# A change to a kernel

A Trainium2 kernel in raw Bass. Each change is traced through the code before it is run; then its result is given, and at the end why.

## The kernel

This version passes the check below. Parts that the changes do not touch are left out, as marked.

~~~python
from contextlib import ExitStack
import concourse.bass as bass
from concourse import mybir
F32 = mybir.dt.float32
I32 = mybir.dt.int32
U32 = mybir.dt.uint32
ALU = mybir.AluOpType
ACT = mybir.ActivationFunctionType
AX = mybir.AxisListType
P = 128
BIG = 1e30
TINY = 1e-30
EPS = 1e-5
def decoder_layer(nc, x, xT, ctx_rows_d, ctx_cols_d, wqkvT_d, bqkv_d, projT_d, projb_d, gamma_d, beta_d, wq_d,
                  keysT_d, table_d, out_d):
    NB, S2, C = ctx_rows_d.shape
    T = x.shape[0] // NB
    NT = T // P
    CC = C // P
    HS = wqkvT_d.shape[1] // 3
    NHEAD = C // HS
    TILES = x.shape[0] // P
    KD, NPH, NK = keysT_d.shape
    NH = NPH // 2
    K = 8
    NE, W2 = table_d.shape
    NG = 4
    RG = (S2 + NG - 1) // NG
    RP = NG * RG
    W = T + 1
    assert NB == P // NG and C == T == 2 * P and W2 == 2 * C and NK == 64 and KD == P and NH == 8
    ctx = ExitStack()
    with ctx:
        def sb(name, shape, dt=F32):
            return ctx.enter_context(nc.sbuf_tensor(name, shape, dt))
        def sem(name):
            return ctx.enter_context(nc.semaphore(name))
        x1_d = nc.dram_tensor("x1_scratch", (x.shape[0], C), F32, kind="Internal").ap()
        x2_d = nc.dram_tensor("x2_scratch", (x.shape[0], C), F32, kind="Internal").ap()
        dist_d = nc.dram_tensor("dist_scratch", (NB, RP * T), F32, kind="Internal").ap()
        bank = [ctx.enter_context(nc.psum_tensor(f"bank{i}", [P, 512], F32)) for i in range(8)]
        ident = sb("ident", [P, P])
        iota_i = sb("iota_i", [P, T], I32)
        iota = sb("iota", [P, T])
        iota8 = sb("iota8", [P, K])
        causal = sb("causal", [P, NT, P])
        ones = sb("ones", [P, RP])
        fold = sb("fold", [P, NB])
        GAP = 32
        wqkv = sb("wqkv", [P, CC, 2 * GAP + HS])
        bias = sb("bias", [2 * GAP + HS, 1])
        proj = sb("proj", [P, C])
        gamma = sb("gamma", [P, CC])
        beta = sb("beta", [P, CC])
        keymap = sb("keymap", [P, CC, NPH * NK])
        bn = sb("bn", [P, CC, NB, 6])
        bn_mv = sb("bn_mv", [P, CC, 2])
        bn_scale = sb("bn_scale", [P, CC])
        bn_shift = sb("bn_shift", [P, CC])
        bn_tmp = sb("bn_tmp", [P, CC])
        eps_col = sb("eps_col", [P, 1])
# ... lines 62 to 116 left out
        pool_rests, dve_rests, act_rests = sem("pool_rests"), sem("dve_rests"), sem("act_rests")
# ... lines 118 to 126 left out
        x2T_ready = sem("x2T_ready")
        score_mm = sem("score_mm")
        scores_read = sem("scores_read")
        sel_ready = sem("sel_ready")
        place_ready = sem("place_ready")
        gate_ready = sem("gate_ready")
        valsT_mm = sem("valsT_mm")
        valsT_ready = sem("valsT_ready")
        hot_ready = sem("hot_ready")
        gated_ready = sem("gated_ready")
        a_mm = sem("a_mm")
        coef_ready = sem("coef_ready")
        h_mm = sem("h_mm")
        gel_ready = sem("gel_ready")
        out_mm = sem("out_mm")
        sum3_done = sem("sum3_done")
        var3_ready = sem("var3_ready")
        std3_ready = sem("std3_ready")
        y_ready = sem("y_ready")
        y_out = [sem(f"y_out{i}") for i in range(2)]
        early = ctx.enter_context(ExitStack())
        ctx_rows = early.enter_context(nc.sbuf_tensor("ctx_rows", [S2, NB, C], F32))
        ctx_norm = early.enter_context(nc.sbuf_tensor("ctx_norm", [RP, NB], F32))
        def rest(eng, spare):
            eng.sem_inc(spare, 1)
        def later(b, n):
            return not (isinstance(b, int) and b < n)
        def pipeline(eng, stages, peel, unroll=2, total=NB):
            def step(i, par):
                for stage, lag in stages:
                    if lag is None:
                        stage()
                        continue
                    b = i - lag
                    if not isinstance(b, int) or 0 <= b < total:
                        stage(b, (par + lag) % 2)
# ... lines 163 to 169 left out
        def dmas(b, par):
            return 8 * (b - par) + 16
        with ExitStack() as st:
            def sa(name, shape, dt=F32):
                return st.enter_context(nc.sbuf_tensor(name, shape, dt))
# ... lines 175 to 207 left out
            def _(sp):
                def one(ap, b):
                    return ap[bass.ds(b, 1)].rearrange("a p t c -> (a p) t c")
# ... lines 211 to 226 left out
                def load_x(b, par):
                    if later(b, 2):
                        sp.wait_ge(sum_done, b - 1)
                    sp.dma_start(x_sb[:, par], one(xb, b)).then_inc(x_in[par], 16)
                def store_x1(b, par):
                    sp.wait_ge(x1_ready, b + 1)
                    sp.dma_start(one(x1b, b), x1_sb[:, par]).then_inc(x1_out[par], 16)
                def store_dist(b, par):
                    sp.wait_ge(root_ready, b + 1)
                    sp.dma_start(dist_d[bass.ds(b, 1)].rearrange("a (i j) -> (a i) j", i=RP),
                                 dist_sb[:, par]).then_inc(dist_out[par], 16)
                for part in range(3):
                    of = slice(HS * part, HS * (part + 1))
                    at = slice(GAP * part, GAP * part + HS)
                    sp.dma_start(wqkv[:, :, at], wqkvT_d[:, of].rearrange("(k p) d -> p k d", k=CC)).then_inc(w_in, 16)
                    sp.dma_start(bias[at, :], bqkv_d[of]).then_inc(w_in, 16)
                pipeline(sp, [(load_xT, 0), (load_x, 5), (store_x1, 7), (store_dist, 10)], 12)
                for par in range(2):
# ... lines 245 to 270 left out
                def squares(b, par):
                    pool.wait_ge(x1T_ready, b + 1)
                    pool.tensor_tensor(x1sq[:, :, :], x1T[:, par], x1T[:, par], ALU.mult)
                    pool.drain()
                    if later(b, 2):
                        pool.wait_ge(dist_mm, b - 1)
                    pool.tensor_tensor(x1sum[:, par, :], x1sq[:, 0, :], x1sq[:, 1, :], ALU.add).then_inc(sq_ready, 1)
                    pool.drain()
                pipeline(pool, [(squares, 0)], 2)
            @block.tensor
            def _(pe):
                def qkv(b, par):
                    pe.wait_ge(xT_in[par], dmas(b, par))
                    if later(b, 1):
                        pe.wait_ge(vT_ready, b)
                    for c in range(CC):
                        mm = pe.matmul(ps_qkv, wqkv[:, c, :], xT_sb[:, par, c, :], start=(c == 0), stop=(c == CC - 1))
                    mm.then_inc(qkv_mm, 1)
                def turn_v(b, par):
                    pe.wait_ge(vT_ready, b + 1)
                    if later(b, 1):
                        pe.wait_ge(v_ready, b)
                    for t in range(NT):
                        mm = pe.transpose(ps_v[:, t, :], vT[:, par, t * P:(t + 1) * P], ident[:, :])
                    mm.then_inc(v_mm, 1)
                def wei(b, par):
                    pe.wait_ge(qk_ready, b + 1)
                    if later(b, 1):
                        pe.wait_ge(weio_ready, b)
                    pe.matmul(ps_wei[:, 0, :], kT[:, par, P:T], qT[:, par, P:T], start=True, stop=True)
                    pe.matmul(ps_wei[:, 1:3, :].rearrange("p k t -> p (k t)"), kT[:, par, 0:P], qT[:, par, :],
                              start=True, stop=True).then_inc(wei_mm, 1)
                def head(b, par):
                    pe.wait_ge(v_ready, b + 1)
                    pe.wait_ge(weid_ready, b + 1)
                    pe.wait_ge(weio_ready, b + 1)
                    if later(b, 1):
                        pe.wait_ge(head_ready, b)
                    pe.matmul(ps_head, v_sb[:, par, 0, :], weiT[:, par, 1:3, :].rearrange("p k t -> p (k t)"),
                              start=True, stop=False)
                    pe.matmul(ps_head[:, P:T], v_sb[:, par, 1, :], weiT[:, par, 0, :], start=False, stop=True)\
                        .then_inc(head_mm, 1)
                def attn(b, par):
                    pe.wait_ge(head_ready, b + 1)
                    if not later(b, 1):
                        pe.wait_ge(setup_v, 1)
                    if later(b, 1):
                        pe.wait_ge(sum_done, b)
                    for t in range(NT):
                        mm = pe.matmul(ps_attn[:, t, :], headT[:, par, t * P:(t + 1) * P], proj[:, :],
                                       start=True, stop=True)
                    mm.then_inc(attn_mm, 1)
                def turn_x1(b, par):
                    pe.wait_ge(x1_ready, b + 1)
                    if later(b, 1):
                        pe.wait_ge(x1T_ready, b)
                    for c in range(CC):
                        for t in range(NT):
                            mm = pe.transpose(ps_x1T[:, c, t * P:(t + 1) * P], x1_sb[:, par, t, c * P:(c + 1) * P],
                                              ident[:, :])
                    mm.then_inc(x1T_mm, 1)
                def dist(b, par):
                    pe.wait_ge(ctxm2_ready, b + 1)
                    pe.wait_ge(x1T_ready, b + 1)
                    if later(b, 1):
                        pe.wait_ge(dist_ready, b)
                    for c in range(CC):
                        pe.matmul(ps_dist, ctxm2[:, par, c, :], x1T[:, par, c, :], start=(c == 0), stop=False)
                    pe.wait_ge(sq_ready, b + 1)
                    pe.matmul(ps_dist, ones[:, :], x1sum[:, par, :], start=False, stop=True).then_inc(dist_mm, 1)
# ... lines 341 to 356 left out
                def wei_off(b, par):
                    act.wait_ge(weid_ready, b + 1)
                    act.wait_ge(wei_mm, b + 1)
                    if later(b, 2):
                        act.wait_ge(head_mm, b - 1)
                    act.activation(weiT[:, par, 2, :], ps_wei[:, 2, :], ACT.Copy).then_inc(weio_ready, 1)
                def x1_cols(b, par):
                    act.wait_ge(x1T_mm, b + 1)
                    if later(b, 2):
                        act.wait_ge(dist_mm, b - 1)
                        act.wait_ge(sq_ready, b - 1)
                    act.activation(x1T[:, par], ps_x1T[:, :, :], ACT.Copy).then_inc(x1T_ready, 1)
                def ctx_scale(b, par):
                    if not later(b, 1):
                        for part in ctx_in:
                            act.wait_ge(part, 32)
                    if later(b, 2):
                        act.wait_ge(dist_mm, b - 1)
                    rest(act, act_rests)
                    act.activation(ctxm2[:, par, :, 0:S2],
                                   ctx_cols[:, :, bass.ds(b, 1), :].rearrange("p k a s -> p k (a s)"),
                                   ACT.Copy, scale=-2.0).then_inc(ctxm2_ready, 1)
                def head(b, par):
                    act.wait_ge(head_mm, b + 1)
                    if later(b, 2):
                        act.wait_ge(attn_mm, b - 1)
                    act.activation(headT[0:HS, par, :], ps_head[0:HS], ACT.Copy).then_inc(head_ready, 1)
                def std(b, par):
                    act.wait_ge(var_ready, b + 1)
                    act.activation(sd1[:, par, :], mv1[:, par, :, 1], ACT.Sqrt, bias=eps_col[:, :])\
                        .then_inc(std_ready, 1)
                def root(b, par):
                    act.wait_ge(dist_ready, b + 1)
                    act.activation(dist_sb[:, par, :], dist_sb[:, par, :], ACT.Sqrt).then_inc(root_ready, 1)
# ... lines 391 to 395 left out
                def v(b, par):
                    dve.wait_ge(v_mm, b + 1)
                    if later(b, 2):
                        dve.wait_ge(head_mm, b - 1)
                    dve.tensor_copy(v_sb[:, par, :, 0:HS], ps_v[:, :, 0:HS]).then_inc(v_ready, 1)
                def wei_diag(b, par):
                    dve.wait_ge(wei_mm, b + 1)
                    if later(b, 2):
                        dve.wait_ge(head_mm, b - 1)
                    dve.tensor_tensor(weiT[:, par, 0:2, :], ps_wei[:, 0:2, :], causal[:, :, :], ALU.mult)\
                        .then_inc(weid_ready, 1)
                def dist(b, par):
                    dve.wait_ge(dist_mm, b + 1)
                    if later(b, 2):
                        dve.wait_ge(dist_out[par], dmas(b, par) - 16)
                    dve.tensor_scalar(dist_sb[:, par, :], ps_dist, ctx_norm[:, bass.ds(b, 1)], TINY, ALU.add, ALU.max)\
                        .then_inc(dist_ready, 1)
                def residual(b, par):
                    dve.wait_ge(attn_mm, b + 1)
                    dve.wait_ge(x_in[par], dmas(b, par))
                    dve.tensor_tensor(y1[:, par], ps_attn, x_sb[:, par], ALU.add).then_inc(sum_done, 1)
                def recip(b, par):
                    dve.wait_ge(std_ready, b + 1)
                    dve.reciprocal(rs1[:, par, :], sd1[:, par, :])
                def settle():
                    dve.drain()
                def stats(b, par):
                    for t in range(NT):
                        dve.bn_stats(out=st1[:, par, t, :], in_=y1[:, par, t, :])
                def aggr(b, par):
                    for t in range(NT):
                        last = dve.bn_aggr(out=mv1[:, par, t, :], in_=st1[:, par, t, :])
                    last.then_inc(var_ready, 1)
                def scale(b, par):
                    if later(b, 2):
                        dve.wait_ge(x1_out[par], dmas(b, par) - 16)
                        dve.wait_ge(x1T_mm, b - 1)
                    for t in range(NT):
                        last = dve.tensor_scalar(x1_sb[:, par, t, :], y1[:, par, t, :], mv1[:, par, t, 0:1],
                                                 rs1[:, par, t:t + 1], ALU.subtract, ALU.mult)
                    last.then_inc(x1_ready, 1)
                def norms(b, par):
                    if isinstance(b, int) and b < NB // 8:
                        dve.wait_ge(ctx_in[b], 32)
                        for k in range(8 * b, 8 * b + 8):
                            dve.tensor_tensor_reduce(out=sq_scr[:, k % 8, :], in0=ctx_rows[:, k, :],
                                                     in1=ctx_rows[:, k, :], scale=1.0, scalar=0.0, op0=ALU.mult,
                                                     op1=ALU.add, accum_out=ctx_norm[0:S2, k:k + 1])
                def setup(b, par):
                    if not later(b, 1):
                        dve.wait_ge(p_in, 64)
                        dve.tensor_reduce(proj[0:HS, :], projT[:, :].rearrange("d (c h) -> d c h", h=NHEAD), AX.X,
                                          ALU.add).then_inc(setup_v, 1)
                        dve.tensor_copy(iota[:, :], iota_i[:, :])
                        dve.tensor_copy(iota8[:, :], iota_i[:, 0:K])
                        dve.tensor_reduce(fold[:, :], ident[:, :].rearrange("p (g b) -> p b g", g=NG), AX.X, ALU.add)
# ... lines 452 to 454 left out
        with ExitStack() as st:
            def sw(name, shape, dt=F32):
                return st.enter_context(nc.sbuf_tensor(name, shape, dt))
# ... lines 458 to 493 left out
                def one(ap, b):
                    return ap[bass.ds(b, 1)].rearrange("a p t c -> (a p) t c")
                def load(b, par):
                    if later(b, 2):
                        sp.wait_ge(sum2_done, b - 1)
                    sp.dma_start(x1_sb[:, par], one(x1b, b)).then_inc(x1_in[par], 16)
                def store(b, par):
                    sp.wait_ge(x2_ready, b + 1)
                    sp.dma_start(one(x2b, b), x2_sb[:, par]).then_inc(x2_out[par], 16)
# ... lines 503 to 524 left out
            def _(act):
# ... lines 526 to 533 left out
                def ramps(b, par):
                    if later(b, 2):
                        act.wait_ge(mask_ready, b - 1)
                    rest(act, act_rests)
                    act.activation(ramp[:, par, :], iota[0:S2, :], ACT.Relu, scale=4.0,
                                   bias=bounds[0:S2, 0, bass.ds(b, 1)]).then_inc(ramp_ready, 1)
                def std(b, par):
                    act.wait_ge(var2_ready, b + 1)
                    act.activation(sd2[:, par, :], mv2[:, par, :, 1], ACT.Sqrt, bias=eps_col[:, :])\
                        .then_inc(std2_ready, 1)
                def norm(b, par):
                    act.wait_ge(shift2_ready, b + 1)
                    if later(b, 2):
                        act.wait_ge(x2_out[par], dmas(b, par) - 16)
                        act.wait_ge(x2T_mm, b - 1)
                    for t in range(NT):
                        last = act.activation(x2_sb[:, par, t, :], y2[:, par, t, :], ACT.Identity,
                                              scale=rs2[:, par, t:t + 1], bias=nb2[:, par, t:t + 1])
                    last.then_inc(x2_ready, 1)
                pipeline(act, [(norm, 4), (ramps, 0), (std, 3)], 6)
                act.wait_ge(bnvar_ready, 1)
                act.activation(bn_tmp[:, :], bn_mv[:, :, 1], ACT.Sqrt, bias=eps_col[:, :]).then_inc(bnstd_ready, 1)
            @block.tensor
            def _(pe):
                pe.wait_ge(wq_in, 32)
                for c in range(CC):
                    for g in range(NPH):
                        mm = pe.matmul(ps_key[2 * c + g // NH][:, (g % NH) * NK:(g % NH + 1) * NK],
                                       wq_rows[:, g, c * P:(c + 1) * P], keysT[:, g, :], start=True, stop=True)
                mm.then_inc(keymap_mm, 1)
                pe.wait_ge(path_done, 1)
                for a in range(2):
                    mm = pe.matmul(ps_bounds[:, a, :], lo_hi[:, a, :], fold[:, :], start=True, stop=True)
                mm.then_inc(bounds_mm, 1)
                def warp(b, par):
                    pe.wait_ge(mask_ready, b + 1)
                    if later(b, 2):
                        pe.wait_ge(sum2_done, b - 1)
                    for t in range(NT):
                        mm = pe.matmul(ps_warp[par][:, t, :], mask[:, par, t * P:(t + 1) * P],
                                       ctx_rows[:, bass.ds(b, 1), :].rearrange("s a c -> s (a c)"),
                                       start=True, stop=True)
                    mm.then_inc(warp_mm, 1)
                def turn(b, par):
                    pe.wait_ge(x2_ready, b + 1)
                    if later(b, 2):
                        pe.wait_ge(bn_done, b - 1)
                    for c in range(CC):
                        for t in range(NT):
                            mm = pe.transpose(ps_x2T[par][:, c, t * P:(t + 1) * P],
                                              x2_sb[:, par, t, c * P:(c + 1) * P], ident[:, :])
                    mm.then_inc(x2T_mm, 1)
                pe.wait_ge(keymap_done, 1)
                pipeline(pe, [(turn, 4), (warp, 1)], 6)
            @block.vector
            def _(dve):
                dve.wait_ge(table_init, 1)
                for g in range(NG):
# ... lines 592 to 597 left out
                    def row(w, t):
                        dve.tensor_tensor(best[q, bass.ds(t, T)], acc[q, bass.ds(w + 1, T)], acc[q, bass.ds(w, T)],
                                          ALU.min)
                        dve.drain()
                        dve.tensor_tensor_scan(acc[q, bass.ds(w + W + 1, T)], best[q, bass.ds(t, T)],
                                               cost[q, bass.ds(t, T)], BIG, ALU.min, ALU.add)
                        dve.drain()
                    U = 10
# ... lines 606 to 629 left out
                def climb(q, r, t, par):
                    dve.scalar_tensor_tensor(out=picked[q, par, :], in0=iota[q, :], scalar=path[q, bass.ds(r + 1, 1)],
                                             in1=best[q, bass.ds(t, T)], op0=ALU.is_le, op1=ALU.mult,
                                             accum_out=path[q, bass.ds(r, 1)])
                    dve.drain()
                for g in range(NG - 1, -1, -1):
# ... lines 636 to 641 left out
                    U = 10
# ... lines 643 to 657 left out
                def masks(b, par):
                    dve.wait_ge(ramp_ready, b + 1)
                    if later(b, 2):
                        dve.wait_ge(warp_mm, b - 1)
                    dve.scalar_tensor_tensor(out=mask[:, par, :], in0=iota[0:S2, :],
                                             scalar=bounds[0:S2, 1, bass.ds(b, 1)], in1=ramp[:, par, :],
                                             op0=ALU.is_le, op1=ALU.min).then_inc(mask_ready, 1)
                def add(b, par):
                    dve.wait_ge(warp_mm, b + 1)
                    dve.wait_ge(x1_in[par], dmas(b, par))
                    if later(b, 2):
                        dve.wait_ge(x2_ready, b - 1)
                    dve.tensor_tensor(y2[:, par], ps_warp[par], x1_sb[:, par], ALU.add).then_inc(sum2_done, 1)
                def stats(b, par):
                    for t in range(NT):
                        dve.bn_stats(out=st2[:, par, t, :], in_=y2[:, par, t, :])
                def aggr(b, par):
                    for t in range(NT):
                        last = dve.bn_aggr(out=mv2[:, par, t, :], in_=st2[:, par, t, :])
                    last.then_inc(var2_ready, 1)
                def recip(b, par):
                    dve.wait_ge(std2_ready, b + 1)
                    dve.reciprocal(rs2[:, par, :], sd2[:, par, :])
                def shift(b, par):
                    dve.scalar_tensor_tensor(out=nb2[:, par, :], in0=mv2[:, par, :, 0], scalar=-1.0,
                                             in1=rs2[:, par, :], op0=ALU.mult, op1=ALU.mult)\
                        .then_inc(shift2_ready, 1)
                def chan_stats(b, par):
                    dve.wait_ge(x2T_mm, b + 1)
                    for c in range(CC):
                        last = dve.bn_stats(out=bn[:, c, bass.ds(b, 1), :].rearrange("p a s -> p (a s)"),
                                            in_=ps_x2T[par][:, c, :])
                    last.then_inc(bn_done, 1)
                def settle():
                    dve.drain()
# ... lines 693 to 695 left out
                for c in range(CC):
                    last = dve.bn_aggr(out=bn_mv[:, c, :], in_=bn[:, c, :, :].rearrange("p b s -> p (b s)"))
                last.then_inc(bnvar_ready, 1)
                dve.wait_ge(bnstd_ready, 1)
                dve.reciprocal(bn_scale[:, :], bn_tmp[:, :])
# ... lines 701 to 706 left out
        early.close()
        with ExitStack() as st:
            def se(name, shape, dt=F32):
                return st.enter_context(nc.sbuf_tensor(name, shape, dt))
            HK = NH * K
            GROUPS = TILES // 2
            NQ = 16
            TQ = P // NQ
            CL = 32
            BUFS = 4
            dnT = se("dnT", [P, CC, CL, P])
            up = se("up", [P, CL, C])
            gelh = se("gelh", [P, 2, CL, 2, P])
            hot_hi = se("hot_hi", [P, BUFS, TQ, P])
            hot_lo = se("hot_lo", [P, BUFS, TQ, 2 * CL])
            offs = se("offs", [P, 2 * CL])
            x2_res = se("x2_res", [P, 2, 2, C])
            x2T = se("x2T", [P, CC, 2, P])
            xnT = se("xnT", [P, CC, 2, P])
            top = se("top", [P, 2, NH, K])
            top_i = se("top_i", [P, 2, NH, K], U32)
            pair = se("pair", [P, NH, K, K])
            sel = se("sel", [P, NH, K])
            sel_i = se("sel_i", [P, NH, K], U32)
# ... lines 731 to 752 left out
            rows_d = table_d[0:P * CL].rearrange("(e c) w -> e c w", c=CL)
            def groups(eng, step):
                for g in range(2):
                    step(g, g)
                with eng.Fori(1, GROUPS // 2 - 1) as j:
                    for par in range(2):
                        step(2 * j + par, par)
                for g in range(GROUPS - 2, GROUPS):
                    step(g, g % 2)
            def within(g, n):
                return not isinstance(g, int) or g + n < GROUPS
            block = st.enter_context(nc.Block())
            @block.sync
            def _(sp):
                def one(ap, g):
                    return ap[bass.ds(g, 1)].rearrange("g p a c -> (g p) a c")
                def store(g, par):
                    sp.wait_ge(y_ready, g + 1)
                    sp.dma_start(one(outg, g), yo[:, par]).then_inc(y_out[par], 16)
                def load_res(g, par):
                    if later(g, 2):
                        sp.wait_ge(sum3_done, g - 1)
                    sp.dma_start(x2_res[:, par], one(x2g, g)).then_inc(res_in[par], 16)
                def load_tile(g, par):
                    sp.wait_ge(xT_mm, g - 1)
                    sp.dma_start(x2_tile[:, par], one(x2g, g)).then_inc(x2_in[par], 16)
# ... lines 779 to 783 left out
                def step(g, par):
                    if within(g, 2):
                        load_tile(g + 2, par)
                    if later(g, 1):
                        store(g - 1, 1 - par)
                    if within(g, 1):
                        load_res(g + 1, 1 - par)
                groups(sp, step)
                store(GROUPS - 1, 1)
                for par in range(2):
                    sp.wait_ge(y_out[par], 16 * GROUPS // 2)
            @block.gpsimd
            def _(pool):
                def gated(g, par, q):
                    pool.wait_ge(hot_ready, g * NQ + (q + 1))
                    rest(pool, pool_rests)
                    pool.tensor_tensor(hot_lo[:, q % BUFS], hot_lo[:, q % BUFS],
                                       valsT[:, par, 2, TQ * q:TQ * (q + 1), None].to_broadcast([P, TQ, 2 * CL]),
                                       ALU.mult).then_inc(gated_ready, 1)
                def step(g, par):
                    for q in range(NQ):
                        gated(g, par, q)
                groups(pool, step)
            @block.tensor
            def _(pe):
                def turn(g, par):
                    pe.wait_ge(x2_in[par], 8 * (g - par) + 16)
                    if later(g, 1):
                        pe.wait_ge(valsT_ready, g)
                        pe.wait_ge(x2T_ready, g)
                        pe.wait_ge(xn_ready, g)
                    for k in range(CC):
                        for a in range(2):
                            mm = pe.transpose(ps_xT[:, k, a, :], x2_tile[:, par, a, k * P:(k + 1) * P], ident[:, :])
                    mm.then_inc(xT_mm, 1)
                def score(g, a):
                    pe.wait_ge(xn_ready, g + 1)
                    if later(g, 1) or a:
                        pe.wait_ge(scores_read, 2 * g + a)
                    for p in range(2):
                        for k in range(CC):
                            mm = pe.matmul(ps_score[p][:, :], xnT[:, k, a, :], keymap[:, k, p * NH * NK:(p + 1) * NH * NK],
                                           start=(k == 0), stop=(k == CC - 1))
                    mm.then_inc(score_mm, 1)
                def turn_vals(g):
                    pe.wait_ge(place_ready, 2 * (g + 1))
                    pe.wait_ge(gate_ready, 2 * (g + 1))
                    pe.wait_ge(x2T_ready, g + 1)
                    pe.wait_ge(xn_ready, g + 1)
                    for v in range(3):
                        mm = pe.transpose(ps_vals[:, v, :], vals[:, v, :, :].rearrange("p a n -> p (a n)"), ident[:, :])
                    mm.then_inc(valsT_mm, 1)
                def hidden(g, q):
                    pe.wait_ge(x2T_ready, g + 1)
                    if later(g, 1) or q >= 2:
                        pe.wait_ge(gel_ready, g * NQ + (q - 1))
                    for c in range(2):
                        for k in range(CC):
                            for half in range(2):
                                rows = slice(half * P // 2, (half + 1) * P // 2)
                                mm = pe.matmul(ps_h[q % 2][rows, c, :], dnT[:, k, 2 * q + c, rows],
                                               x2T[:, k, :, :].rearrange("p a t -> p (a t)"),
                                               start=(k == 0), stop=(k == CC - 1))
                    mm.then_inc(h_mm, 1)
                def coefs(g, q):
                    pe.wait_ge(gated_ready, g * NQ + (q + 1))
                    if later(g, 1) or q >= 2:
                        pe.wait_ge(coef_ready, g * NQ + (q - 1))
                    for t in range(TQ):
                        for half in range(2):
                            rows = slice(half * P // 2, (half + 1) * P // 2)
                            mm = pe.matmul(ps_a[q % 2][rows, t * 2 * CL:(t + 1) * 2 * CL], hot_hi[:, q % BUFS, t, rows],
                                           hot_lo[:, q % BUFS, t, :], start=True, stop=True)
                    mm.then_inc(a_mm, 1)
                def output(g, par, a, some):
                    if some[0] == 0:
                        pe.wait_ge(coef_ready, NQ * (g + 1))
                        if a == 0 and later(g, 1):
                            pe.wait_ge(sum3_done, g)
                    for c in some:
                        mm = pe.matmul(ps_out[:, a, :], gelh[:, par, c, a, :], up[:, c, :],
                                       start=(c == 0), stop=(c == CL - 1))
                    if some[-1] == CL - 1:
                        mm.then_inc(out_mm, 1)
                turn(0, 0)
                score(0, 0)
                for q in range(NQ):
# ... lines 871 to 874 left out
                    for k in range(CC):
                        for c in range(2):
                            mm = pe.transpose(ps_dn[q % 4][:, k, c, :], dn[:, 2 * q + c, k * P:(k + 1) * P], ident[:, :])
                    mm.then_inc(dnT_mm, 1)
                pe.wait_ge(dnT_ready, NQ)
                score(0, 1)
                for q in range(NQ):
# ... lines 882 to 887 left out
                def step(g, par):
                    for q in range(NQ):
                        coefs(g, q)
                        if q == 10 and within(g, 1):
                            turn_vals(g + 1)
                        if q == NQ - 1 and within(g, 2):
                            turn(g + 2, par)
                        if within(g, 1):
                            hidden(g + 1, q)
                    if within(g, 2):
                        score(g + 2, 0)
                    output(g, par, 0, range(0, CL // 2))
                    if within(g, 2):
                        score(g + 2, 1)
                    output(g, par, 0, range(CL // 2, CL))
                    output(g, par, 1, range(0, CL))
                groups(pe, step)
            @block.scalar
            def _(act):
                def norm_in(g):
                    act.wait_ge(xT_mm, g + 1)
                    if later(g, 1):
                        act.wait_ge(score_mm, 2 * g)
                    rest(act, act_rests)
                    for k in range(CC):
                        last = act.activation(xnT[:, k, :, :], ps_xT[:, k, :, :], ACT.Identity,
                                              scale=bn_scale[:, k:k + 1], bias=bn_shift[:, k:k + 1])
                    last.then_inc(xn_ready, 1)
                def raw_in(g):
                    if later(g, 1):
                        act.wait_ge(h_mm, NQ * g)
                    rest(act, act_rests)
                    act.activation(x2T[:, :, :, :], ps_xT[:, :, :, :], ACT.Copy).then_inc(x2T_ready, 1)
                def gates(g, a):
                    act.wait_ge(sel_ready, 2 * g + (a + 1))
                    if later(g, 1):
                        act.wait_ge(valsT_mm, g)
                    rest(act, act_rests)
                    act.activation(vals[:, 2, a, :], sel[:, :, :].rearrange("p h k -> p (h k)"), ACT.Sigmoid)\
                        .then_inc(gate_ready, 1)
                def vals_cols(g, par):
                    act.wait_ge(valsT_mm, g + 1)
                    rest(act, act_rests)
                    act.activation(valsT[:, par], ps_vals[:, :, :], ACT.Copy).then_inc(valsT_ready, 1)
                def gelu(g, par, q):
                    act.wait_ge(h_mm, g * NQ + (q + 1))
                    rest(act, act_rests)
                    act.activation(gelh[:, par, 2 * q:2 * q + 2, :, :].rearrange("p c a t -> p c (a t)"), ps_h[q % 2],
                                   ACT.Gelu).then_inc(gel_ready, 1)
                def std(g):
                    act.wait_ge(var3_ready, g + 1)
                    rest(act, act_rests)
                    act.activation(sd3[:, :], mv3[:, :, 1], ACT.Sqrt, bias=eps_col[:, :]).then_inc(std3_ready, 1)
                act.wait_ge(norm_ready, 1)
                norm_in(0)
                raw_in(0)
                for q in range(NQ):
                    act.wait_ge(dnT_mm, q + 1)
                    act.activation(dnT[:, :, 2 * q:2 * q + 2, :], ps_dn[q % 4], ACT.Copy).then_inc(dnT_ready, 1)
                gates(0, 0)
                for q in range(NQ):
                    gelu(0, 0, q)
                gates(0, 1)
                vals_cols(0, 0)
                norm_in(1)
                raw_in(1)
                gates(1, 0)
                gates(1, 1)
                def step(g, par):
                    for q in range(NQ):
                        if q == 11 and within(g, 1):
                            vals_cols(g + 1, 1 - par)
                        if q == NQ - 1 and within(g, 2):
                            norm_in(g + 2)
                        if within(g, 1):
                            gelu(g + 1, 1 - par, q)
                        if q == 3 and later(g, 1):
                            std(g - 1)
                    if within(g, 2):
                        raw_in(g + 2)
                        gates(g + 2, 0)
                        gates(g + 2, 1)
                groups(act, step)
                std(GROUPS - 1)
            @block.vector
            def _(dve):
                def route(g, a):
                    dve.wait_ge(score_mm, 2 * g + (a + 1))
                    rest(dve, dve_rests)
                    for p in range(2):
                        for h in range(NH):
                            dve.max(out=top[:, p, h, :], in_=ps_score[p][:, h * NK:(h + 1) * NK])
                    dve.drain()
                    for p in range(2):
                        for h in range(NH):
                            last = dve.max_index(out=top_i[:, p, h, :], in_max=top[:, p, h, :],
                                                 in_values=ps_score[p][:, h * NK:(h + 1) * NK])
                    last.then_inc(scores_read, 1)
                    dve.tensor_tensor(pair[:, :], top[:, 0, :, :, None].to_broadcast([P, NH, K, K]),
                                      top[:, 1, :, None, :].to_broadcast([P, NH, K, K]), ALU.add)
                    dve.drain()
                    if later(g, 1) or a:
                        dve.wait_ge(gate_ready, 2 * g + a)
                        rest(dve, dve_rests)
                    for h in range(NH):
                        last = dve.max(out=sel[:, h, :], in_=pair[:, h, :, :].rearrange("p a b -> p (a b)"))
                    last.then_inc(sel_ready, 1)
                    dve.drain()
                    for h in range(NH):
                        dve.max_index(out=sel_i[:, h, :], in_max=sel[:, h, :],
                                      in_values=pair[:, h, :, :].rearrange("p a b -> p (a b)"))
                    dve.drain()
                    flat_i = sel_i[:, :, :].rearrange("p h k -> p (h k)")
                    dve.tensor_scalar(half_i[:, 0, :], flat_i, 3, None, ALU.logical_shift_right)
                    dve.tensor_scalar(half_i[:, 1, :], flat_i, K - 1, None, ALU.bitwise_and)
                    dve.drain()
                    for p in range(2):
                        dve.tensor_tensor(pick[:, p], half_i[:, p, :, None].to_broadcast([P, HK, K]),
                                          iota8[:, None, :].to_broadcast([P, HK, K]), ALU.is_equal)
                    dve.drain()
                    for p in range(2):
                        by_head = pick[:, p].rearrange("p (h k) j -> p h k j", h=NH)
                        dve.tensor_tensor(by_head, by_head, top_i[:, p, :, None, :].to_broadcast([P, NH, K, K]), ALU.mult)
                    dve.drain()
                    for p in range(2):
                        dve.tensor_reduce(half_key[:, p, :], pick[:, p], AX.X, ALU.add)
                    dve.drain()
                    dve.tensor_scalar(upper[:, :], half_key[:, 1, :], float(CL), None, ALU.is_ge)
                    dve.drain()
                    if later(g, 1):
                        dve.wait_ge(valsT_mm, g)
                        rest(dve, dve_rests)
                    dve.scalar_tensor_tensor(out=vals[:, 0, a, :], in0=half_key[:, 0, :], scalar=2.0, in1=upper[:, :],
                                             op0=ALU.mult, op1=ALU.add)
                    dve.scalar_tensor_tensor(out=vals[:, 1, a, :], in0=upper[:, :], scalar=-float(CL),
                                             in1=half_key[:, 1, :], op0=ALU.mult, op1=ALU.add).then_inc(place_ready, 1)
                def hots(g, par, q):
                    if q == 0:
                        dve.wait_ge(valsT_ready, g + 1)
                    if later(g, 1) or q >= BUFS:
                        dve.wait_ge(a_mm, g * NQ + (q + 1 - BUFS))
                    rest(dve, dve_rests)
                    some = slice(TQ * q, TQ * (q + 1))
                    dve.tensor_tensor(hot_hi[:, q % BUFS], iota[:, None, 0:P].to_broadcast([P, TQ, P]),
                                      valsT[:, par, 0, some, None].to_broadcast([P, TQ, P]), ALU.is_equal)
                    dve.tensor_tensor(hot_lo[:, q % BUFS], offs[:, None, :].to_broadcast([P, TQ, 2 * CL]),
                                      valsT[:, par, 1, some, None].to_broadcast([P, TQ, 2 * CL]), ALU.is_equal)\
                        .then_inc(hot_ready, 1)
                def coefs(g, par, q):
                    if q == 0:
                        dve.wait_ge(gel_ready, NQ * (g + 1))
                    dve.wait_ge(a_mm, g * NQ + (q + 1))
                    rest(dve, dve_rests)
                    some = gelh[:, par, :, :, TQ * q:TQ * (q + 1)]
                    dve.tensor_tensor(some, ps_a[q % 2][:, :].rearrange("p (t a c) -> p c a t", t=TQ, a=2), some, ALU.mult)\
                        .then_inc(coef_ready, 1)
                def norm(g, par):
                    dve.wait_ge(out_mm, 2 * (g + 1))
                    dve.wait_ge(res_in[par], 8 * (g - par) + 16)
                    dve.tensor_tensor(y3[:, :, :], ps_out[:, :, :], x2_res[:, par], ALU.add).then_inc(sum3_done, 1)
                    dve.drain()
                    for a in range(2):
                        dve.bn_stats(out=st3[:, a, :], in_=y3[:, a, :])
                    dve.drain()
                    for a in range(2):
                        last = dve.bn_aggr(out=mv3[:, a, :], in_=st3[:, a, :])
                    last.then_inc(var3_ready, 1)
                def scale(g, par):
                    dve.wait_ge(std3_ready, g + 1)
                    dve.reciprocal(rs3[:, :], sd3[:, :])
                    dve.drain()
                    if later(g, 2):
                        dve.wait_ge(y_out[par], 8 * (g - par))
                    for a in range(2):
                        last = dve.tensor_scalar(yo[:, par, a, :], y3[:, a, :], mv3[:, a, 0:1], rs3[:, a:a + 1],
                                                 ALU.subtract, ALU.mult)
                    last.then_inc(y_ready, 1)
                dve.tensor_copy(offs[0:64, :], iota[0:64, 0:2 * CL])
                dve.tensor_scalar(offs[64:P, :], iota[64:P, 0:2 * CL], -float(CL), None, ALU.add)
                dve.drain()
                route(0, 0)
                route(0, 1)
                AHEAD = 3
                for q in range(AHEAD):
                    hots(0, 0, q)
                route(1, 0)
                route(1, 1)
                def step(g, par):
                    for q in range(NQ):
                        if q + AHEAD < NQ:
                            hots(g, par, q + AHEAD)
                        elif within(g, 1):
                            hots(g + 1, 1 - par, q + AHEAD - NQ)
                        coefs(g, par, q)
                        if q == 0 and later(g, 1):
                            norm(g - 1, 1 - par)
                        if q == 6 and later(g, 1):
                            scale(g - 1, 1 - par)
                    if within(g, 2):
                        route(g + 2, 0)
                        route(g + 2, 1)
                groups(dve, step)
                norm(GROUPS - 1, 1)
                scale(GROUPS - 1, 1)
def kernel(x, ctx_1024, L0_attn_qkv_w, L0_attn_qkv_b, L0_attn_proj_w, L0_attn_proj_b, L0_ffn_bn_gamma,
           L0_ffn_bn_beta, L0_ffn_w_q, L0_ffn_keys_p, L0_ffn_down, L0_ffn_up):
    import numpy as np
    import concourse.bacc as bacc
    from concourse import mybir
    from concourse.bass_utils import run_bass_kernel_spmd as run
    B, T, C = x.shape
# ... lines 1099 to 1120 left out
    for name, v in ins.items():
        arrays[f"in_{name}"] = v
        args.append(nc.dram_tensor(f"in_{name}", v.shape, mybir.dt.from_np(v.dtype), kind="ExternalInput").ap())
    args.append(nc.dram_tensor("out_y", (B * T, C), mybir.dt.float32, kind="ExternalOutput").ap())
# ... lines 1125 to 1128 left out
~~~

## The check

Each version is built for the chip and then run in the instruction-level simulator with its race detector on. The run must end, and the outputs must be finite and agree with the reference within bounds. A version can fail by a data race, a semaphore race, a deadlock, NaN or inf, wrong values, a read of memory that it has not written, or a refusal by the build. The simulator fills memory that was never written with NaN and refuses most reads of bytes that still belong to an earlier tile.

## Change 1, to the kernel above

~~~diff
--- before.py
+++ after.py
@@ -40,16 +40,11 @@
         dist_d = nc.dram_tensor("dist_scratch", (NB, RP * T), F32, kind="Internal").ap()
         bank = [ctx.enter_context(nc.psum_tensor(f"bank{i}", [P, 512], F32)) for i in range(8)]
         ident = sb("ident", [P, P])
-        iota_i = sb("iota_i", [P, T], I32)
         iota = sb("iota", [P, T])
         iota8 = sb("iota8", [P, K])
-        causal = sb("causal", [P, NT, P])
         ones = sb("ones", [P, RP])
         fold = sb("fold", [P, NB])
         GAP = 32
-        wqkv = sb("wqkv", [P, CC, 2 * GAP + HS])
-        bias = sb("bias", [2 * GAP + HS, 1])
-        proj = sb("proj", [P, C])
         gamma = sb("gamma", [P, CC])
         beta = sb("beta", [P, CC])
         keymap = sb("keymap", [P, CC, NPH * NK])
@@ -133,7 +128,8 @@
         valsT_mm = sem("valsT_mm")
         valsT_ready = sem("valsT_ready")
         hot_ready = sem("hot_ready")
-        gated_ready = sem("gated_ready")
+        gated_pool = sem("gated_pool")
+        gated_act = sem("gated_act")
         a_mm = sem("a_mm")
         coef_ready = sem("coef_ready")
         h_mm = sem("h_mm")
@@ -147,6 +143,11 @@
         early = ctx.enter_context(ExitStack())
         ctx_rows = early.enter_context(nc.sbuf_tensor("ctx_rows", [S2, NB, C], F32))
         ctx_norm = early.enter_context(nc.sbuf_tensor("ctx_norm", [RP, NB], F32))
+        iota_i = early.enter_context(nc.sbuf_tensor("iota_i", [P, T], I32))
+        causal = early.enter_context(nc.sbuf_tensor("causal", [P, NT, P], F32))
+        wqkv = early.enter_context(nc.sbuf_tensor("wqkv", [P, CC, 2 * GAP + HS], F32))
+        bias = early.enter_context(nc.sbuf_tensor("bias", [2 * GAP + HS, 1], F32))
+        proj = early.enter_context(nc.sbuf_tensor("proj", [P, C], F32))
         def rest(eng, spare):
             eng.sem_inc(spare, 1)
         def later(b, n):
@@ -713,12 +714,13 @@
             NQ = 16
             TQ = P // NQ
             CL = 32
-            BUFS = 4
+            RING = 4
+            SPARE = 2
             dnT = se("dnT", [P, CC, CL, P])
             up = se("up", [P, CL, C])
             gelh = se("gelh", [P, 2, CL, 2, P])
-            hot_hi = se("hot_hi", [P, BUFS, TQ, P])
-            hot_lo = se("hot_lo", [P, BUFS, TQ, 2 * CL])
+            hot_hi = se("hot_hi", [P, RING + SPARE, TQ, P])
+            hot_lo = se("hot_lo", [P, RING + SPARE, TQ, 2 * CL])
             offs = se("offs", [P, 2 * CL])
             x2_res = se("x2_res", [P, 2, 2, C])
             x2T = se("x2T", [P, CC, 2, P])
@@ -759,6 +761,12 @@
                         step(2 * j + par, par)
                 for g in range(GROUPS - 2, GROUPS):
                     step(g, g % 2)
+            def slot(q):
+                return RING + q if q < SPARE else q % RING
+            def freed_by(q):
+                if q < SPARE:
+                    return q + 1 - NQ
+                return q + 1 - RING if q >= RING + SPARE else NQ - RING + q % RING + 1 - NQ
             def within(g, n):
                 return not isinstance(g, int) or g + n < GROUPS
             block = st.enter_context(nc.Block())
@@ -797,11 +805,11 @@
                 def gated(g, par, q):
                     pool.wait_ge(hot_ready, g * NQ + (q + 1))
                     rest(pool, pool_rests)
-                    pool.tensor_tensor(hot_lo[:, q % BUFS], hot_lo[:, q % BUFS],
+                    pool.tensor_tensor(hot_lo[:, slot(q)], hot_lo[:, slot(q)],
                                        valsT[:, par, 2, TQ * q:TQ * (q + 1), None].to_broadcast([P, TQ, 2 * CL]),
-                                       ALU.mult).then_inc(gated_ready, 1)
+                                       ALU.mult).then_inc(gated_pool, 1)
                 def step(g, par):
-                    for q in range(NQ):
+                    for q in range(0, NQ, 2):
                         gated(g, par, q)
                 groups(pool, step)
             @block.tensor
@@ -846,14 +854,14 @@
                                                start=(k == 0), stop=(k == CC - 1))
                     mm.then_inc(h_mm, 1)
                 def coefs(g, q):
-                    pe.wait_ge(gated_ready, g * NQ + (q + 1))
+                    pe.wait_ge(gated_act if q % 2 else gated_pool, g * (NQ // 2) + (q // 2 + 1))
                     if later(g, 1) or q >= 2:
                         pe.wait_ge(coef_ready, g * NQ + (q - 1))
                     for t in range(TQ):
                         for half in range(2):
                             rows = slice(half * P // 2, (half + 1) * P // 2)
-                            mm = pe.matmul(ps_a[q % 2][rows, t * 2 * CL:(t + 1) * 2 * CL], hot_hi[:, q % BUFS, t, rows],
-                                           hot_lo[:, q % BUFS, t, :], start=True, stop=True)
+                            mm = pe.matmul(ps_a[q % 2][rows, t * 2 * CL:(t + 1) * 2 * CL], hot_hi[:, slot(q), t, rows],
+                                           hot_lo[:, slot(q), t, :], start=True, stop=True)
                     mm.then_inc(a_mm, 1)
                 def output(g, par, a, some):
                     if some[0] == 0:
@@ -934,6 +942,14 @@
                     rest(act, act_rests)
                     act.activation(gelh[:, par, 2 * q:2 * q + 2, :, :].rearrange("p c a t -> p c (a t)"), ps_h[q % 2],
                                    ACT.Gelu).then_inc(gel_ready, 1)
+                def gated(g, par, q):
+                    act.wait_ge(hot_ready, g * NQ + (q + 1))
+                    rest(act, act_rests)
+                    for t in range(TQ):
+                        at = TQ * q + t
+                        last = act.activation(hot_lo[:, slot(q), t, :], hot_lo[:, slot(q), t, :], ACT.Identity,
+                                              scale=valsT[:, par, 2, at:at + 1])
+                    last.then_inc(gated_act, 1)
                 def std(g):
                     act.wait_ge(var3_ready, g + 1)
                     rest(act, act_rests)
@@ -953,6 +969,7 @@
                 raw_in(1)
                 gates(1, 0)
                 gates(1, 1)
+                gated(0, 0, 1)
                 def step(g, par):
                     for q in range(NQ):
                         if q == 11 and within(g, 1):
@@ -961,10 +978,16 @@
                             norm_in(g + 2)
                         if within(g, 1):
                             gelu(g + 1, 1 - par, q)
-                        if q == 3 and later(g, 1):
-                            std(g - 1)
+                        if q % 2:
+                            if q + 2 < NQ:
+                                gated(g, par, q + 2)
+                            elif within(g, 1):
+                                gated(g + 1, 1 - par, q + 2 - NQ)
                     if within(g, 2):
                         raw_in(g + 2)
+                    if later(g, 1):
+                        std(g - 1)
+                    if within(g, 2):
                         gates(g + 2, 0)
                         gates(g + 2, 1)
                 groups(act, step)
@@ -1024,13 +1047,13 @@
                 def hots(g, par, q):
                     if q == 0:
                         dve.wait_ge(valsT_ready, g + 1)
-                    if later(g, 1) or q >= BUFS:
-                        dve.wait_ge(a_mm, g * NQ + (q + 1 - BUFS))
+                    if later(g, 1) or q >= RING + SPARE:
+                        dve.wait_ge(a_mm, g * NQ + freed_by(q))
                     rest(dve, dve_rests)
                     some = slice(TQ * q, TQ * (q + 1))
-                    dve.tensor_tensor(hot_hi[:, q % BUFS], iota[:, None, 0:P].to_broadcast([P, TQ, P]),
+                    dve.tensor_tensor(hot_hi[:, slot(q)], iota[:, None, 0:P].to_broadcast([P, TQ, P]),
                                       valsT[:, par, 0, some, None].to_broadcast([P, TQ, P]), ALU.is_equal)
-                    dve.tensor_tensor(hot_lo[:, q % BUFS], offs[:, None, :].to_broadcast([P, TQ, 2 * CL]),
+                    dve.tensor_tensor(hot_lo[:, slot(q)], offs[:, None, :].to_broadcast([P, TQ, 2 * CL]),
                                       valsT[:, par, 1, some, None].to_broadcast([P, TQ, 2 * CL]), ALU.is_equal)\
                         .then_inc(hot_ready, 1)
                 def coefs(g, par, q):
@@ -1068,24 +1091,31 @@
                 route(0, 0)
                 route(0, 1)
                 AHEAD = 3
-                for q in range(AHEAD):
+                for q in range(AHEAD + SPARE):
                     hots(0, 0, q)
                 route(1, 0)
                 route(1, 1)
                 def step(g, par):
                     for q in range(NQ):
-                        if q + AHEAD < NQ:
+                        if SPARE <= q < NQ - AHEAD:
                             hots(g, par, q + AHEAD)
-                        elif within(g, 1):
+                        elif q >= SPARE and within(g, 1):
                             hots(g + 1, 1 - par, q + AHEAD - NQ)
                         coefs(g, par, q)
                         if q == 0 and later(g, 1):
                             norm(g - 1, 1 - par)
-                        if q == 6 and later(g, 1):
-                            scale(g - 1, 1 - par)
                     if within(g, 2):
                         route(g + 2, 0)
+                    if later(g, 1):
+                        scale(g - 1, 1 - par)
+                    if within(g, 1):
+                        hots(g + 1, 1 - par, AHEAD)
+                    if within(g, 2):
                         route(g + 2, 1)
+                    else:
+                        dve.drain()
+                    if within(g, 1):
+                        hots(g + 1, 1 - par, AHEAD + 1)
                 groups(dve, step)
                 norm(GROUPS - 1, 1)
                 scale(GROUPS - 1, 1)
~~~

### Trace

1. The hunks, in diff order.
 - `iota_i`, `causal`, `wqkv`, `bias`, `proj` leave `ctx` and are created, same shapes, on `early`.
 - `gated_ready` becomes `gated_pool` and `gated_act`.
 - `BUFS = 4` becomes `RING = 4` and `SPARE = 2`; `hot_hi` and `hot_lo` go from 4 to 6 slots; `slot` and `freed_by` are new.
 - GpSimd `gated` handles even q only; ScalarE gets a new `gated` for odd q, eight `Identity` activations each.
 - PE `coefs` waits on one of the two new semaphores and indexes by `slot(q)`.
 - ScalarE `std` moves from q == 3 to after `raw_in`.
 - VectorE `hots` changes slot and wait, five are issued ahead, `scale` moves behind `route(g + 2, 0)`, and `hots(g + 1, 1 - par, AHEAD)` and `AHEAD + 1` close the step.

2. Lifetimes. `early.close()` runs before the third section. The printed uses of `wqkv`, `bias`, `proj`, `causal` and `iota_i` all lie in the first section (the sync engine's loads, `qkv`, `attn`, `wei_diag`, `setup`). `ctx_rows` is already freed at the same point. Lines 62 to 116, before the new definitions, are left out; no printed line there uses these names.

3. Space in the third section. `hot_hi` grows by 2·8·128·4 = 8192 bytes and `hot_lo` by 2·8·64·4 = 4096, together 12288. The move frees 1024 + 1024 + 1024 plus `wqkv` and `bias`, under 4 KiB in all.
 Printed section tensors: `dnT` 32768, `up` 32768, `gelh` 65536, `hot_hi` 24576, `hot_lo` 12288, `offs` 256, `x2_res` 4096, `x2T` and `xnT` 4096, `top` and `top_i` 1024, `pair` 2048, `sel` and `sel_i` 512: 179968. Uses imply about 20300 more for `pick`, `vals`, `valsT`, `y3`, `yo`, `x2_tile` and small ones, and `keymap`, `bn`, `iota` and the like about 12000. That is near 212000, against about 208 KiB by the Trainium skill's SBUF page (224 KiB less 16 KiB scratch). Lines 731 to 752 (and where `dn` lives) are left out, so the exact total cannot be formed. What is visible fits narrowly.

4. Slots. `slot` gives q = 0→4, 1→5, 2→2, 3→3, 4→0, 5→1, 6→2, …, 14→2, 15→3. Does `freed_by` name each slot's previous user?
 - q = 0: −15, so `a_mm >= 16g − 15`, count of (g−1, q 0), slot 4. q = 1: −14, (g−1, 1), slot 5.
 - q = 2: −1, (g−1, 14), slot 2. q = 3: 0, (g−1, 15), slot 3. q = 4: −3, (g−1, 12), slot 0. q = 5: −2, (g−1, 13), slot 1.
 - q = 6: 3, (g, 2), slot 2. q = 15: 12, (g, 11), slot 3.
 All match. For g = 0 the guard `q >= RING + SPARE` skips exactly the six first uses.

5. Order of `hots`. Preamble: q 0 to 4. Step g: loop q = 2..12 issues 5..15; q = 13, 14, 15 issues (g+1) 0, 1, 2; the tail issues 3, then 4. The sequence is gapless, so `hot_ready >= g * NQ + (q + 1)` means exactly that q. The last step issues none beyond GROUPS − 1, by `within(g, 1)`.

6. Counts of the gating semaphores. Pool: q = 0, 2, …, 14, eight per group. ScalarE: `gated(0, 0, 1)`, then q = 1→3, …, 13→15, 15→(g+1, 1), eight per group. PE waits `g * 8 + (q // 2 + 1)`: q = 0 and q = 1 give 8g + 1, q = 15 gives 8g + 8. Each semaphore has one incrementing engine, so no other increment can meet a wait. Even q uses slots 4, 2, 0 and odd q 5, 3, 1, so Pool and ScalarE never share a slot. A VectorE rewrite waits `a_mm`, which follows the PE's wait on the gating.

7. ScalarE operands. `scale=valsT[:, par, 2, at:at + 1]` is a [P, 1] pointer; the ScalarE page lists such pointers as legal, and `norm_in` uses `Identity` with one. Does ScalarE read its own `vals_cols` write unordered? `gated` waits `hot_ready`, and `hots` q = 0 waits `valsT_ready, g + 1`, so completion is chained. Overwrite: `vals_cols(g + 1)` waits `valsT_mm`; `turn_vals(g + 1)` sits after PE `coefs(g, 10)`, hence after `coefs(g − 1, 14)` and `coefs(g − 1, 15)`, which between them waited for both gatings of g − 1. The older half of `valsT` is free.

8. Does the in-loop ScalarE wait form a cycle? At ScalarE q it needs `hots(g, q + 2)`, issued at VectorE iteration q − 1 behind `coefs(g, q − 2)`, which needs PE `coefs(g, q − 2)`. That follows `hidden(g + 1, q − 3)`, needing gelu of q − 5 only. For q = 1, `hots(g, 3)` lies in the previous step's tail. At q = 15, `gated(g + 1, 1)` needs `hots(g + 1, 1)` from VectorE q = 14, after `coefs(g, 13)`; its `valsT_ready` came from ScalarE q = 11. `norm_in(g + 2)` needs PE `turn` after `coefs(g, 15)`, whose gating was issued at ScalarE q = 13. Every dependency points backward.

9. The tail. VectorE `route(g + 2, 0)` needs PE `score(g + 2, 0)`, which needs `norm_in`, and `gate_ready` 2(g + 2), already given in the preceding step. `scale(g − 1)` needs `std3_ready` g; ScalarE runs `std(g − 1)` after `raw_in`, before `gates(g + 2, 0)`, and `var3_ready` came at VectorE q = 0. `route(g + 2, 1)` then needs `gates(g + 2, 0)` and `score(g + 2, 1)`, which needs `coef_ready` 16(g + 1) and `scores_read`; both exist. `hots(g + 1, 3)` needs `a_mm` 16(g + 1), issued before the scores.

10. Sync queue. `store(g − 1)` now blocks until the end of VectorE step g. `load_tile(g + 2)` precedes it in that step, so `turn(g + 2)` is supplied. `load_res(g + 1)` follows it and is needed only by `norm(g + 1)` in step g + 2. No cycle.

11. Does `norm(g)` overwrite `y3` or `mv3` while `scale(g − 1)` still reads? Between them stand the drains of `route(g + 2, 1)`, or the explicit `else: dve.drain()` in the last two steps. In those steps `mv3` reaches `scale` through `var3_ready` and `std3_ready`, plus the drain after `reciprocal`. `sd3` is rewritten by `std(g)` only after `norm(g)`'s `var3_ready`, behind the earlier reciprocal. The end pairs `std(GROUPS - 1)` with `norm` and `scale` of that group.

12. Weighing. Arithmetic is unchanged: each odd tile gets the same product, and no new PSUM access appears. The riskiest new access is ScalarE's in-place rewrite of `hot_lo[:, slot(q), t, :]`; `act.wait_ge(hot_ready, …)` closes it before, and PE's `gated_act` wait closes it after. The remaining risk is the tight SBUF total over unseen lines. The forecast is that the version passes.

Verdict before the run: it passes the check (chance of passing: 85 in 100).

### Result

The version passed the check. It also gave the right result on a Trainium2 chip.

## Why change 1 passed

A near version failed with a data race:

~~~text
RaceCondition: Single-core race (core 0)
WRITE(hot_hi) without proper synchronization with prior op READ(hot_hi) which is PE instruction #1281, but this WRITE is only synchronized with PE instructions through #1256.
Prior Instruction I-4541 :  PE Matmult wait:S[coef_ready]>=11 out=[dt.float32@bank5_set:[[512, 64], [1, 64]]] in=[dt.float32@hot_lo_set:[[3072, 128], [1, 64]], dt.float32@hot_hi_set:[[6144, 128], [1, 64]]] start_tensor_calc=True stop_tensor_calc=True tile_size=(128, 64) tile_position=(0, 0) 
[cut]
~~~

From that version to this one (the hunks that bear on the fault; 5 others are left out):

~~~diff
--- before.py
+++ after.py
@@ -715,11 +715,11 @@
             TQ = P // NQ
             CL = 32
-            BUFS = 6
-            AHEAD = 5
+            RING = 4
+            SPARE = 2
             dnT = se("dnT", [P, CC, CL, P])
             up = se("up", [P, CL, C])
             gelh = se("gelh", [P, 2, CL, 2, P])
-            hot_hi = se("hot_hi", [P, BUFS, TQ, P])
-            hot_lo = se("hot_lo", [P, BUFS, TQ, 2 * CL])
+            hot_hi = se("hot_hi", [P, RING + SPARE, TQ, P])
+            hot_lo = se("hot_lo", [P, RING + SPARE, TQ, 2 * CL])
             offs = se("offs", [P, 2 * CL])
             x2_res = se("x2_res", [P, 2, 2, C])
@@ -762,4 +762,10 @@
                 for g in range(GROUPS - 2, GROUPS):
                     step(g, g % 2)
+            def slot(q):
+                return RING + q if q < SPARE else q % RING
+            def freed_by(q):
+                if q < SPARE:
+                    return q + 1 - NQ
+                return q + 1 - RING if q >= RING + SPARE else NQ - RING + q % RING + 1 - NQ
             def within(g, n):
                 return not isinstance(g, int) or g + n < GROUPS
@@ -800,5 +806,5 @@
                     pool.wait_ge(hot_ready, g * NQ + (q + 1))
                     rest(pool, pool_rests)
-                    pool.tensor_tensor(hot_lo[:, q % BUFS], hot_lo[:, q % BUFS],
+                    pool.tensor_tensor(hot_lo[:, slot(q)], hot_lo[:, slot(q)],
                                        valsT[:, par, 2, TQ * q:TQ * (q + 1), None].to_broadcast([P, TQ, 2 * CL]),
                                        ALU.mult).then_inc(gated_pool, 1)
@@ -855,6 +861,6 @@
                         for half in range(2):
                             rows = slice(half * P // 2, (half + 1) * P // 2)
-                            mm = pe.matmul(ps_a[q % 2][rows, t * 2 * CL:(t + 1) * 2 * CL], hot_hi[:, q % BUFS, t, rows],
-                                           hot_lo[:, q % BUFS, t, :], start=True, stop=True)
+                            mm = pe.matmul(ps_a[q % 2][rows, t * 2 * CL:(t + 1) * 2 * CL], hot_hi[:, slot(q), t, rows],
+                                           hot_lo[:, slot(q), t, :], start=True, stop=True)
                     mm.then_inc(a_mm, 1)
                 def output(g, par, a, some):
@@ -942,5 +948,5 @@
                     for t in range(TQ):
                         at = TQ * q + t
-                        last = act.activation(hot_lo[:, q % BUFS, t, :], hot_lo[:, q % BUFS, t, :], ACT.Identity,
+                        last = act.activation(hot_lo[:, slot(q), t, :], hot_lo[:, slot(q), t, :], ACT.Identity,
                                               scale=valsT[:, par, 2, at:at + 1])
                     last.then_inc(gated_act, 1)
@@ -1043,11 +1048,11 @@
                     if q == 0:
                         dve.wait_ge(valsT_ready, g + 1)
-                    if later(g, 1) or q >= BUFS:
-                        dve.wait_ge(a_mm, g * NQ + (q + 1 - BUFS))
+                    if later(g, 1) or q >= RING + SPARE:
+                        dve.wait_ge(a_mm, g * NQ + freed_by(q))
                     rest(dve, dve_rests)
                     some = slice(TQ * q, TQ * (q + 1))
-                    dve.tensor_tensor(hot_hi[:, q % BUFS], iota[:, None, 0:P].to_broadcast([P, TQ, P]),
+                    dve.tensor_tensor(hot_hi[:, slot(q)], iota[:, None, 0:P].to_broadcast([P, TQ, P]),
                                       valsT[:, par, 0, some, None].to_broadcast([P, TQ, P]), ALU.is_equal)
-                    dve.tensor_tensor(hot_lo[:, q % BUFS], offs[:, None, :].to_broadcast([P, TQ, 2 * CL]),
+                    dve.tensor_tensor(hot_lo[:, slot(q)], offs[:, None, :].to_broadcast([P, TQ, 2 * CL]),
                                       valsT[:, par, 1, some, None].to_broadcast([P, TQ, 2 * CL]), ALU.is_equal)\
                         .then_inc(hot_ready, 1)
~~~

The easiest place to break was slot reuse across groups: `NQ = 16` is not a multiple of six slots. The version keeps a per-group map, `return RING + q if q < SPARE else q % RING`, and `freed_by` names that slot's last reader: q = 0 gives −15, (g−1, 0) on slot 4; q = 2 gives −1, (g−1, 14) on slot 2; q = 6 gives 3, (g, 2).

The near version used `q % BUFS` with `BUFS = 6` and waited `a_mm >= g * NQ + (q + 1 - BUFS)`. For g = 1, q = 0 that is 11, so group 0 is done through q = 10, but slot 0 was last read by q = 12. The message's PE read waits `coef_ready>=11`, which is `coefs(0, 12)` (12 − 1). The writer is not named; likely it is `hots(1, 0)`. Counting matmuls from the end of `hidden(1, 10)`, which `valsT_ready` likely orders: 16 for `coefs(0, 11)`, 8 for `hidden(1, 11)`, then the first of `coefs(0, 12)`: 25, equal to 1281 − 1256.

The rule, from the code and the message: a slot's rewrite must wait for that slot's own last reader. PE finishing matmuls in order, by the TensorE page, lets one count stand for it.

The trace in hindsight. Step 4 decided it: it paired every listed `freed_by` value with the slot's previous user, the pairing that the near version gets wrong. Step 12 ranked the in-place `hot_lo` rewrite as riskiest; the near run shows the fault at `hot_hi` reuse, which step 4 had already closed. Step 2 rested partly on left-out lines, and step 3's total on sizes inferred for unprinted tensors; the successful build settles the space. The run also settles the wait cycles asked about in steps 8 to 10 for this input. The chip's right result was reported separately from the simulator's pass.

To carry over. When a ring of buffers is enlarged under a loop whose group length is not a multiple of the slot count, list for the first slots of a new group the last reader of each slot and compare it with the count waited for.
